# Layer-norm statistics of x gathered inside the first MoE stage for the linear-attention stage, with a rewrite of the transpose-bank wait helper in the attention stage

A Trainium2 kernel in raw Bass, reviewed for correctness before it was run.

## The reference

~~~python
import numpy as np
import jax
import jax.numpy as jnp
def _softmax(x, axis=-1):
    return jax.nn.softmax(x, axis=axis)
def _gelu(x):
    return jax.nn.gelu(x, approximate=True)
def _silu(x):
    return jax.nn.silu(x)
def _sigmoid(x):
    return jax.nn.sigmoid(x)
def _layernorm(x, axis=-1, eps=1e-05):
    m = jnp.mean(x, axis=axis, keepdims=True)
    v = jnp.var(x, axis=axis, keepdims=True)
    return (x - m) / jnp.sqrt(v + eps)
def _scatter_add(tgt, idx, src, axis=0):
    return tgt.at[idx].add(src)
def _segment_sum(src, seg, n):
    return jax.ops.segment_sum(src, seg, n)
kernel_name = 'mk_macaron_d2_jaxref_r8_bc55f7'
def setup_inputs(seed: int=0):
    np.random.seed(seed)
    _w = jnp.asarray
    def _L0_attn_setup():
        import jax, jax.numpy as jnp
        import numpy as np
        DIM = 128
        HEADS = 16
        DIM_HEAD = 64
        INNER = HEADS * DIM_HEAD
        EPS = 1e-10
        def safe_softmax(s):
            m = jnp.max(s, axis=-1, keepdims=True)
            e = jnp.exp(s - m)
            return e / (jnp.sum(e, axis=-1, keepdims=True) + EPS)
        key = jax.random.key(seed)
        ks = jax.random.split(key, 6)
        B, N = (4, 256)
        x = jax.random.normal(ks[0], (B, N, DIM), dtype=jnp.float32)
        s_in = 1.0 / np.sqrt(DIM)
        s_inner = 1.0 / np.sqrt(INNER)
        Wq = jax.random.uniform(ks[1], (INNER, DIM), jnp.float32, -s_in, s_in)
        Wk = jax.random.uniform(ks[2], (INNER, DIM), jnp.float32, -s_in, s_in)
        Wv = jax.random.uniform(ks[3], (INNER, DIM), jnp.float32, -s_in, s_in)
        Wo = jax.random.uniform(ks[4], (DIM, INNER), jnp.float32, -s_inner, s_inner)
        bo = jax.random.uniform(ks[5], (DIM,), jnp.float32, -s_inner, s_inner)
        return {'x': x, 'Wq': Wq, 'Wk': Wk, 'Wv': Wv, 'Wo': Wo, 'bo': bo}
    _L0_attn_in = _L0_attn_setup()
    def _L0_ffn_setup():
        import jax, jax.numpy as jnp
        import numpy as np
        BLOCK = 16
        _GRID = jnp.array([0.0, 0.5, 1.0, 1.5, 2.0, 3.0, 4.0, 6.0], dtype=jnp.float32)
        _MID = jnp.array([0.25, 0.75, 1.25, 1.75, 2.5, 3.5, 5.0], dtype=jnp.float32)
        def fp4_quant_dequant(x):
            shape = x.shape
            xb = x.reshape(shape[:-1] + (shape[-1] // BLOCK, BLOCK))
            scale = jnp.max(jnp.abs(xb), axis=-1, keepdims=True) / 6.0
            scale = jnp.maximum(scale, jnp.float32(1e-12))
            xn = xb / scale
            idx = jnp.searchsorted(_MID, jnp.abs(xn))
            q = _GRID[idx] * jnp.sign(xn) * scale
            return q.reshape(shape)
        def fp4_linear(x, w):
            xq = fp4_quant_dequant(x)
            wq = fp4_quant_dequant(w)
            return jnp.einsum('bsk,nk->bsn', xq, wq)
        key = jax.random.key(seed)
        k1, k2, k3, k4 = jax.random.split(key, 4)
        H, I = (128, 352)
        x = jax.random.normal(k1, (4, 512, H), dtype=jnp.float32)
        w_gate = jax.random.normal(k2, (I, H), dtype=jnp.float32) * 0.02
        w_up = jax.random.normal(k3, (I, H), dtype=jnp.float32) * 0.02
        w_down = jax.random.normal(k4, (H, I), dtype=jnp.float32) * 0.02
        return {'x': x, 'w_gate': w_gate, 'w_up': w_up, 'w_down': w_down}
    _L0_ffn_in = _L0_ffn_setup()
    def _L1_attn_setup():
        import jax, jax.numpy as jnp
        import numpy as np
        DIM = 128
        DEPTH = 6
        LN_EPS = 1e-05
        def _layernorm(x, gamma, beta):
            mu = jnp.mean(x, axis=-1, keepdims=True)
            var = jnp.mean(jnp.square(x - mu), axis=-1, keepdims=True)
            return (x - mu) * jax.lax.rsqrt(var + LN_EPS) * gamma + beta
        key = jax.random.key(seed)
        ks = jax.random.split(key, 6)
        b, n, d = (4, 256, DIM)
        x = jax.random.normal(ks[0], (b, n, d), dtype=jnp.float32)
        w_qkv = jax.random.normal(ks[1], (DEPTH, d, 3 * d), dtype=jnp.float32) * 0.02
        w_out = jax.random.normal(ks[2], (DEPTH, d, d), dtype=jnp.float32) * 0.02
        b_out = jnp.zeros((DEPTH, d), dtype=jnp.float32)
        gamma = jnp.ones((DEPTH, d), dtype=jnp.float32)
        beta = jnp.zeros((DEPTH, d), dtype=jnp.float32)
        return {'x': x, 'w_qkv': w_qkv, 'w_out': w_out, 'b_out': b_out, 'gamma': gamma, 'beta': beta}
    _L1_attn_in = _L1_attn_setup()
    def _L1_ffn_setup():
        import jax, jax.numpy as jnp
        import numpy as np
        B, S, D = (4, 128, 128)
        E, K = (8, 2)
        H = 2 * D
        key = jax.random.key(seed)
        ks = jax.random.split(key, 5)
        x = jax.random.normal(ks[0], (B, S, D), dtype=jnp.float32)
        Wg = jax.random.normal(ks[1], (E, D), dtype=jnp.float32) * 0.02
        W1 = jax.random.normal(ks[2], (E, H, D), dtype=jnp.float32) * 0.02
        W2 = jax.random.normal(ks[3], (E, H, D), dtype=jnp.float32) * 0.02
        W3 = jax.random.normal(ks[4], (E, D, H), dtype=jnp.float32) * 0.02
        return {'x': x, 'Wg': Wg, 'W1': W1, 'W2': W2, 'W3': W3}
    _L1_ffn_in = _L1_ffn_setup()
    _d = {'L0_attn_x': _L0_attn_in['x'], 'L0_attn_Wq': _L0_attn_in['Wq'], 'L0_attn_Wk': _L0_attn_in['Wk'], 'L0_attn_Wv': _L0_attn_in['Wv'], 'L0_attn_Wo': _L0_attn_in['Wo'], 'L0_attn_bo': _L0_attn_in['bo'], 'L0_ffn_w_gate': _L0_ffn_in['w_gate'], 'L0_ffn_w_up': _L0_ffn_in['w_up'], 'L0_ffn_w_down': _L0_ffn_in['w_down'], 'L1_attn_w_qkv': _L1_attn_in['w_qkv'], 'L1_attn_w_out': _L1_attn_in['w_out'], 'L1_attn_b_out': _L1_attn_in['b_out'], 'L1_attn_gamma': _L1_attn_in['gamma'], 'L1_attn_beta': _L1_attn_in['beta'], 'L1_ffn_Wg': _L1_ffn_in['Wg'], 'L1_ffn_W1': _L1_ffn_in['W1'], 'L1_ffn_W2': _L1_ffn_in['W2'], 'L1_ffn_W3': _L1_ffn_in['W3']}
    _x0 = _d['L0_attn_x']
    _d['L0_attn_x'] = jax.random.normal(jax.random.fold_in(jax.random.key(seed), 1), (8, 512, 128), dtype=_x0.dtype)
    del _x0
    return _d
def reference(L0_attn_x, L0_attn_Wq, L0_attn_Wk, L0_attn_Wv, L0_attn_Wo, L0_attn_bo, L0_ffn_w_gate, L0_ffn_w_up, L0_ffn_w_down, L1_attn_w_qkv, L1_attn_w_out, L1_attn_b_out, L1_attn_gamma, L1_attn_beta, L1_ffn_Wg, L1_ffn_W1, L1_ffn_W2, L1_ffn_W3):
    def _L0_attn_ref(x, Wq, Wk, Wv, Wo, bo):
        import jax, jax.numpy as jnp
        import numpy as np
        DIM = 128
        HEADS = 16
        DIM_HEAD = 64
        INNER = HEADS * DIM_HEAD
        EPS = 1e-10
        def safe_softmax(s):
            m = jnp.max(s, axis=-1, keepdims=True)
            e = jnp.exp(s - m)
            return e / (jnp.sum(e, axis=-1, keepdims=True) + EPS)
        B, N, _ = x.shape
        scale = DIM_HEAD ** (-0.5)
        def split_heads(t):
            return t.reshape(B, N, HEADS, DIM_HEAD).transpose(0, 2, 1, 3)
        q = split_heads(x @ Wq.T)
        k = split_heads(x @ Wk.T)
        v = split_heads(x @ Wv.T)
        sim = jnp.einsum('bhid,bhjd->bhij', q, k) * scale
        attn = safe_softmax(sim)
        out = jnp.einsum('bhij,bhjd->bhid', attn, v)
        out = out.transpose(0, 2, 1, 3).reshape(B, N, INNER)
        return out @ Wo.T + bo
    def _L0_ffn_ref(x, w_gate, w_up, w_down):
        import jax, jax.numpy as jnp
        import numpy as np
        BLOCK = 16
        _GRID = jnp.array([0.0, 0.5, 1.0, 1.5, 2.0, 3.0, 4.0, 6.0], dtype=jnp.float32)
        _MID = jnp.array([0.25, 0.75, 1.25, 1.75, 2.5, 3.5, 5.0], dtype=jnp.float32)
        def fp4_quant_dequant(x):
            shape = x.shape
            xb = x.reshape(shape[:-1] + (shape[-1] // BLOCK, BLOCK))
            scale = jnp.max(jnp.abs(xb), axis=-1, keepdims=True) / 6.0
            scale = jnp.maximum(scale, jnp.float32(1e-12))
            xn = xb / scale
            idx = jnp.searchsorted(_MID, jnp.abs(xn))
            q = _GRID[idx] * jnp.sign(xn) * scale
            return q.reshape(shape)
        def fp4_linear(x, w):
            xq = fp4_quant_dequant(x)
            wq = fp4_quant_dequant(w)
            return jnp.einsum('bsk,nk->bsn', xq, wq)
        gate = fp4_linear(x, w_gate)
        y = fp4_linear(x, w_up)
        h = jax.nn.silu(gate) * y
        return fp4_linear(h, w_down)
    def _L1_attn_ref(x, w_qkv, w_out, b_out, gamma, beta):
        import jax, jax.numpy as jnp
        import numpy as np
        DIM = 128
        DEPTH = 6
        LN_EPS = 1e-05
        def _layernorm(x, gamma, beta):
            mu = jnp.mean(x, axis=-1, keepdims=True)
            var = jnp.mean(jnp.square(x - mu), axis=-1, keepdims=True)
            return (x - mu) * jax.lax.rsqrt(var + LN_EPS) * gamma + beta
        depth = w_qkv.shape[0]
        for l in range(depth):
            residual = x
            h = _layernorm(x, gamma[l], beta[l])
            qkv = h @ w_qkv[l]
            q, k, v = jnp.split(qkv, 3, axis=-1)
            q = jax.nn.softmax(q, axis=1)
            k = jax.nn.softmax(k, axis=2)
            context = jnp.einsum('bic,bjc->bij', k, v)
            out = jnp.einsum('bic,bij->bjc', q, context)
            out = out @ w_out[l] + b_out[l]
            x = out + residual
        return x
    def _L1_ffn_ref(x, Wg, W1, W2, W3):
        import jax, jax.numpy as jnp
        import numpy as np
        B, S, D = (4, 128, 128)
        E, K = (8, 2)
        H = 2 * D
        gate_out = jnp.einsum('bsd,ed->bse', x, Wg)
        top_v, top_i = jax.lax.top_k(gate_out, K)
        probs = jax.nn.softmax(top_v, axis=-1)
        out = jnp.zeros_like(x)
        for e in range(E):
            w_e = jnp.sum(probs * (top_i == e), axis=-1)
            h1 = jnp.einsum('bsd,hd->bsh', x, W1[e])
            h2 = jnp.einsum('bsd,hd->bsh', x, W2[e])
            g = h1 * jax.nn.sigmoid(h1) * h2
            y = jnp.einsum('bsh,dh->bsd', g, W3[e])
            out = out + y * w_e[..., None]
        return out
    x = L0_attn_x
    x = x + 0.5 * _L0_ffn_ref(_layernorm(x, axis=-1), L0_ffn_w_gate, L0_ffn_w_up, L0_ffn_w_down)
    x = x + _L0_attn_ref(_layernorm(x, axis=-1), L0_attn_Wq, L0_attn_Wk, L0_attn_Wv, L0_attn_Wo, L0_attn_bo)
    x = x + 0.5 * _L0_ffn_ref(_layernorm(x, axis=-1), L0_ffn_w_gate, L0_ffn_w_up, L0_ffn_w_down)
    x = x + 0.5 * _L1_ffn_ref(_layernorm(x, axis=-1), L1_ffn_Wg, L1_ffn_W1, L1_ffn_W2, L1_ffn_W3)
    x = x + _L1_attn_ref(_layernorm(x, axis=-1), L1_attn_w_qkv, L1_attn_w_out, L1_attn_b_out, L1_attn_gamma, L1_attn_beta)
    x = x + 0.5 * _L1_ffn_ref(_layernorm(x, axis=-1), L1_ffn_Wg, L1_ffn_W1, L1_ffn_W2, L1_ffn_W3)
    return x
_drawn_inputs = setup_inputs
def setup_inputs(seed=0):
    import zlib
    import numpy as np
    out = dict(_drawn_inputs(seed))
    spreads = {'L1_attn_b_out': (0.0, 0.1), 'L1_attn_gamma': (1.0, 0.6), 'L1_attn_beta': (0.0, 0.8)}
    factors = {'L0_attn_Wq': 5.1,
     'L0_attn_Wk': 5.061,
     'L0_attn_Wv': 3.155,
     'L0_attn_Wo': 3.175,
     'L0_attn_bo': 2.81,
     'L0_ffn_w_gate': 5.691,
     'L0_ffn_w_up': 5.532,
     'L0_ffn_w_down': 5.553,
     'L1_attn_w_qkv': 8.0,
     'L1_attn_w_out': 8.0,
     'L1_ffn_Wg': 8.0,
     'L1_ffn_W1': 8.0,
     'L1_ffn_W2': 8.0,
     'L1_ffn_W3': 8.0}
    for name, (base, spread) in spreads.items():
        noise = np.random.default_rng([zlib.crc32(name.encode()), seed]).standard_normal(out[name].shape)
        drawn = base * np.exp(spread * noise) if base else spread * noise
        out[name] = jnp.asarray(drawn.astype(out[name].dtype))
    for name, factor in factors.items():
        out[name] = (out[name] * factor).astype(out[name].dtype)
    return out
~~~

## The kernel before

This version passed the check below.

Parts that the change does not touch are left out, as marked.

~~~python
from contextlib import ExitStack
import concourse.bass as bass
from concourse import mybir
F32 = mybir.dt.float32
I32 = mybir.dt.int32
F16 = mybir.dt.float16
ALU = mybir.AluOpType
ACT = mybir.ActivationFunctionType
AX = mybir.AxisListType
ds = bass.ds
P = 128
NB = 8
TPB = 4
SEQ = TPB * P
NT = NB * TPB
HEADS, DH = 16, 64
PAIRS = HEADS // 2
UPP = 2 * TPB
INTER = 352
INTER_PAD = 384
BLK = 16
E = 8
EH = 256
DEPTH = 6
LN_EPS = 1e-5
SM_EPS = 1e-10
W_ATTN = 64.0
W_MOE = 256.0
EXP_MASK = 0x7F800000
RSQRT_SEED = float(0x5F3759DF)
ROUND_TO_HALF = 1.5 * 2.0 ** 22
class Chain:
    def __init__(self, eng, sem, base=0):
        self.eng, self.sem, self.base, self.n = eng, sem, base, 0
    def link(self, ins):
        self.n += 1
        ins.then_inc(self.sem, 1)
        self.eng.wait_ge(self.sem, self.base + self.n)
LN_LINKS = 15
FP4_LINKS = 8
def ln_stats(nc, ch, src, w, summed=False):
    v, n = nc.vector, src.shape[1]
    if not summed:
# ... lines 44 to 107 left out
class Scope:
    def __init__(self, nc, ctx, tag):
        self.nc, self.ctx, self.tag = nc, ctx, tag
    def sb(self, name, shape, dt=F32):
        return self.ctx.enter_context(self.nc.sbuf_tensor(f"{self.tag}_{name}", shape, dt))
    def bank(self, name, n=1):
        shape = [P, 512] if n == 1 else [P, n, 512]
        return self.ctx.enter_context(self.nc.psum_tensor(f"{self.tag}_{name}", shape, F32))
    def sem(self, name):
        return self.ctx.enter_context(self.nc.semaphore(f"{self.tag}_{name}"))
def load_stage(nc, mem, dram):
    with ExitStack() as ctx:
# ... lines 120 to 130 left out
        REST = INTER - 2 * P
        with nc.Block() as block:
# ... lines 133 to 149 left out
            def _(act):
                act.wait_ge(loaded, 80)
                act.wait_ge(mem["x_loaded"], 16 * NB)
                act.dma_start(mem["w12T"][:, :, 0:EH], dram["w1T"]).then_inc(mem["moe_w_loaded"], 16)
                act.dma_start(mem["w12T"][:, :, EH:2 * EH], dram["w2T"]).then_inc(mem["moe_w_loaded"], 16)
                act.dma_start(mem["w3T"][:], dram["w3T"].rearrange("e (j p) d -> p e j d", p=P)).then_inc(mem["moe_w_loaded"], 16)
                act.dma_start(mem["wgT"][:], dram["wgT"]).then_inc(mem["moe_w_loaded"], 16)
                act.dma_start(mem["wqkv"][:], dram["w_qkv"].rearrange("l d n -> d l n")).then_inc(mem["l1_w_loaded"], 16)
                act.dma_start(mem["wv1T"][:], dram["wv1T"].rearrange("l c d -> c l d")).then_inc(mem["l1_w_loaded"], 16)
# ... lines 159 to 198 left out
def ffn_stage(nc, mem, tag):
    UT = 2
    UPG = 4
    GT = UT * UPG
    UNITS = NT // UT
    with ExitStack() as ctx:
# ... lines 205 to 224 left out
        GROUPS = NT // GT
        HALF = GT * P // 2
        with nc.Block() as block:
            @block.vector
            def _(dve):
# ... lines 230 to 238 left out
                def add(n):
                    dve.wait_ge(down_done, n)
                    xt = mem["x"][:, (n - 1) * UT:n * UT, :]
                    nc.vector.scalar_tensor_tensor(out=xt, in0=down[:, 0:UT * P].rearrange("p (t d) -> p t d", d=P), scalar=0.5,
                                                   in1=xt, op0=ALU.mult, op1=ALU.add).then_inc(added, 1)
                ch = Chain(dve, chain)
                x_part(0, ch)
# ... lines 246 to 309 left out
            def _(pe):
# ... lines 311 to 325 left out
                def way_down(n):
# ... lines 327 to 336 left out
                    if n:
                        pe.wait_ge(added, n)
                    for t in range(UT):
                        for j in range(3):
# ... lines 341 to 358 left out
                way_down(UNITS - 1)
def norm_stage(nc, mem, tag, gating, splits, w_loaded=None, late_splits=(), summed=False):
    with ExitStack() as ctx:
        s = Scope(nc, ctx, tag)
# ... lines 363 to 376 left out
        with nc.Block() as block:
            @block.vector
            def _(dve):
                ch = Chain(dve, chain)
                ln_stats(nc, ch, mem["x"][:], lnw, summed)
                for b in range(NB):
                    dve.wait_ge(t_done, b + 1)
                    ln_apply(nc, mem["x"][:, b * TPB:(b + 1) * TPB, :], xn[b % 2][:], lnw, b * TPB).then_inc(xn_done, 1)
                if not gating:
                    return
                bc = lambda a: a.unsqueeze(2).to_broadcast(wide)
                rank = mem["rank"][:].unsqueeze(1).to_broadcast(wide)
                v = nc.vector
# ... lines 390 to 400 left out
                dve.wait_ge(ex_done, 1)
                ch.link(v.tensor_scalar(p1[:], ex[:], 1.0, None, ALU.add))
                ch.link(v.reciprocal(p1[:], p1[:]))
                ch.link(v.scalar_tensor_tensor(out=p2[:], in0=ex[:], scalar=0.5 / W_MOE ** 2, in1=p1[:], op0=ALU.mult, op1=ALU.mult))
                ch.link(v.tensor_scalar(p1[:], p1[:], 0.5 / W_MOE ** 2, None, ALU.mult))
                ch.link(v.tensor_tensor(is1[:], is1[:], bc(p1[:]), ALU.mult))
                ch.link(v.tensor_tensor(is2[:], is2[:], bc(p2[:]), ALU.mult))
                ch.link(v.tensor_tensor(mem["we"][:], is1[:], is2[:], ALU.add))
            @block.scalar
            def _(act):
# ... lines 411 to 419 left out
                for b in range(NB + 1):
# ... lines 421 to 426 left out
                    if gating and b:
                        act.wait_ge(l_done, b)
                        nc.scalar.copy(logits[:, (b - 1) * TPB:b * TPB, :],
                                       logit_bank[(b - 1) % 2][:, 0:TPB * E].rearrange("p (t e) -> p t e", e=E)).then_inc(l_out, 1)
                weights_high(late_splits, len(splits))
                if gating:
                    act.wait_ge(gap_done, 1)
                    nc.scalar.activation(ex[:], v2[:], ACT.Exp).then_inc(ex_done, 1)
            @block.gpsimd
            def _(pool):
# ... lines 437 to 442 left out
                for b in range(NB):
                    cols = slice(b * SEQ, (b + 1) * SEQ)
                    pool.wait_ge(x_hi, b + 3)
                    nc.gpsimd.tensor_tensor(mem["xT"][:, 1, cols], xTb[b % 2][:], mem["xT"][:, 0, cols], ALU.subtract)\
                      .then_inc(x_lo, 1)
                weights_low(late_splits, len(splits))
            @block.tensor
            def _(pe):
                nc.tensor.sem_inc(t_done, 2)
                nc.tensor.sem_inc(x_hi, 2)
                if gating:
                    pe.wait_ge(mem["moe_w_loaded"], 64)
                for b in range(NB + 1):
                    if b < NB:
# ... lines 457 to 461 left out
                    if gating and b:
# ... lines 463 to 466 left out
                        for t in range(TPB):
                            last = nc.tensor.matmul(logit_bank[k][:, t * E:(t + 1) * E], xTb[k][:, t * P:(t + 1) * P],
                                                    mem["wgT"][:], start=True, stop=True)
                        last.then_inc(l_done, 1)
def attn_stage(nc, mem, tag):
    with ExitStack() as ctx:
# ... lines 473 to 487 left out
        pv, out = s.bank("pv"), s.bank("out")
        (zeroed, x_copied, s_done, max_done, exp_done, chain, rinv_done, pn_done, t_done, t_out_act, t_out_dve, proj_done,
         hi_done, lo_done, stacked, v_out, pv_done, pv_out, out_done, biased, x_added, pool_turn) = (s.sem(n) for n in (
             "zeroed", "x_copied", "s_done", "max_done", "exp_done", "chain", "rinv_done", "pn_done", "t_done", "t_out_act",
             "t_out_dve", "proj_done", "hi_done", "lo_done", "stacked", "v_out", "pv_done", "pv_out", "out_done", "biased",
             "x_added", "pool_turn"))
        UPB = PAIRS * UPP
        LOOK = 3
        BY_ACT, BY_DVE = (3, 5, 7), (0, 1, 2, 4, 6)
        LOW, STACK = (1, 2), (2, 3)
        halves = (slice(0, DH), slice(DH, P))
        XY = [(0, 0), (0, 1), (1, 0)]
        def turned_out(engine, copy, n, p, i):
            engine.wait_ge(t_done, n + 1)
            head, qt = divmod(i, TPB)
            copy(pT[p % 2][:, head, :, qt * P:(qt + 1) * P], turn[i % 2][:].rearrange("p (t q) -> p t q", q=P))\
                .then_inc(t_out_act if i in BY_ACT else t_out_dve, 1)
        with nc.Block() as block:
            @block.gpsimd
            def _(pool):
# ... lines 508 to 525 left out
                with pool.Fori(0, NB) as b:
                    for p in range(PAIRS):
                        g = b * PAIRS + p
                        for i in range(UPP):
                            u = p * UPP + i
                            if i == LOW[0]:
                                low(g + 1, 0)
# ... lines 533 to 535 left out
                            if p == 3 and i == 6:
                                pool.wait_ge(x_added, b + 1)
                                nc.gpsimd.sem_inc(pool_turn, 1)
                                xt = mem["x"][:, ds(b * TPB, TPB), :]
                                nc.gpsimd.tensor_tensor(xt, xt, mem["bo"][:].unsqueeze(1).to_broadcast([P, TPB, P]), ALU.add)\
                                  .then_inc(biased, 1)
            @block.vector
            def _(dve):
                def neg_max(n, i):
                    dve.wait_ge(s_done, n + 1)
                    nc.vector.tensor_reduce(nmax[:, i % 4:i % 4 + 1], score[i % 2][:], AX.X, ALU.max, negate=True)\
                      .then_inc(max_done, 1)
                def inv_sum(n, i):
                    dve.wait_ge(exp_done, n + 1)
                    c = slice(i % 4, i % 4 + 1)
                    nc.vector.tensor_scalar(esum[:, c], esum[:, c], SM_EPS, None, ALU.add).then_inc(chain, 1)
                    dve.wait_ge(chain, n + 1)
                    nc.vector.reciprocal(rinv[:, c], esum[:, c]).then_inc(rinv_done, 1)
# ... lines 554 to 568 left out
                def add_x(n, b):
                    dve.wait_ge(out_done, n)
                    dve.wait_ge(biased, n)
                    xt = mem["x"][:, ds(b * TPB, TPB), :]
                    nc.vector.tensor_tensor(xt, out[:].rearrange("p (t d) -> p t d", d=P), xt, ALU.add).then_inc(x_added, 1)
                nc.vector.tensor_copy(xb[:], mem["xT"][:, :, 0:SEQ]).then_inc(x_copied, 1)
                nc.vector.memset(oT[0][:], 0.0).then_inc(zeroed, 1)
                nc.vector.memset(out[:], 0.0).then_inc(zeroed, 1)
                nc.vector.sem_inc(t_out_dve, 1)
                nc.vector.sem_inc(pv_out, 1)
                stack_q(0, 0)
# ... lines 580 to 585 left out
                with dve.Fori(0, NB) as b:
                    for p in range(PAIRS):
                        g = b * PAIRS + p
                        for i in range(UPP):
                            u = p * UPP + i
                            n = b * UPB + u
                            neg_max(n + LOOK, u + LOOK)
                            inv_sum(n + 2, u + 2)
                            if i in BY_DVE:
                                turned_out(dve, nc.vector.tensor_copy, n, p, i)
                            if i == STACK[0]:
# ... lines 597 to 599 left out
                            if i == 6 and p == PAIRS - 2:
                                dve.wait_ge(proj_done, 3 * g + 6)
                                nc.vector.tensor_copy(xb[:], mem["xT"][:, :, ds(((b + 1) & (NB - 1)) * SEQ, SEQ)])\
                                  .then_inc(x_copied, 1)
                            if i == 0 and p == 2:
# ... lines 605 to 609 left out
            def _(act):
# ... lines 611 to 622 left out
                def values_in(g, pair):
                    act.wait_ge(proj_done, 3 * g + 3)
                    nc.scalar.mul(vv[pair % 4][:].rearrange("p t d -> p (t d)"), proj[(3 * pair + 2) % 2][:], 1.0 / W_ATTN)\
                      .then_inc(v_out, 1)
                nc.scalar.sem_inc(t_out_act, 1)
                high(0, 0, proj[0])
                high(0, 1, proj[1])
# ... lines 630 to 632 left out
                with act.Fori(0, NB) as b:
                    for p in range(PAIRS):
                        g = b * PAIRS + p
                        for i in range(UPP):
                            u = p * UPP + i
                            n = b * UPB + u
                            exp(n + LOOK, u + LOOK)
                            if i in BY_ACT:
                                turned_out(act, nc.scalar.copy, n, p, i)
                            if i == 0:
# ... lines 643 to 648 left out
            def _(pe):
                def scores(n, u):
                    pair, i = divmod(u, UPP)
                    head, qt = divmod(i, TPB)
                    if u >= 2:
# ... lines 654 to 658 left out
                def project(g, pair, which):
# ... lines 660 to 669 left out
                    if which < 2:
                        for i, (w_part, x_part) in enumerate(XY):
                            last = nc.tensor.matmul(bank[:], w[:, w_part, cols], xb[:, x_part, :], start=(i == 0), stop=(i == 2))
                    else:
                        for t in range(TPB):
                            tile = slice(t * P, (t + 1) * P)
                            for i, (x_part, w_part) in enumerate(XY):
                                last = nc.tensor.matmul(bank[:, tile], xb[:, x_part, tile], w[:, w_part, cols],
                                                        start=(i == 0), stop=(i == 2))
                    last.then_inc(proj_done, 1)
                def values(pair, j):
                    kt, head = divmod(j, 2)
                    rows = halves[head]
                    last = nc.tensor.matmul(pv[rows, :], vv[pair % 4][:, kt, rows], pT[pair % 2][:, head, kt, :],
                                            start=(kt == 0), stop=(kt == TPB - 1))
                    if j == UPP - 1:
                        last.then_inc(pv_done, 1)
                def output(pair):
                    for t in range(TPB):
                        tile = slice(t * P, (t + 1) * P)
                        last = nc.tensor.matmul(out[:, tile], oT[pair % 2][:, tile], mem["woT"][:, pair % PAIRS, :],
                                                start=(pair == 0 and t == 0), stop=(pair % PAIRS == PAIRS - 1), skip_group_check=True)
                    return last
                def turn_bank_free(g, i):
                    ahead, j = (0, i - 2) if i >= 2 else (len(BY_ACT), i - 2 + UPP)
                    if j in BY_ACT:
                        pe.wait_ge(t_out_act, len(BY_ACT) * g + 2 + BY_ACT.index(j) - (len(BY_ACT) if i < 2 else 0))
                    else:
                        pe.wait_ge(t_out_dve, len(BY_DVE) * g + 2 + BY_DVE.index(j) - (len(BY_DVE) if i < 2 else 0))
                def pair_turned(g):
                    pe.wait_ge(t_out_act, len(BY_ACT) * g + 1)
                    pe.wait_ge(t_out_dve, len(BY_DVE) * g + 1)
                VALUES = {1: (0,), 2: (1, 2), 4: (3, 4), 6: (5, 6), 7: (7,)}
                pe.wait_ge(x_copied, 1)
                for which in range(3):
                    project(0, 0, which)
                pe.wait_ge(stacked, 2)
                for i in range(LOOK):
                    scores(i, i)
                pe.wait_ge(zeroed, 4)
                with pe.Fori(0, NB) as b:
                    for p in range(PAIRS):
                        g = b * PAIRS + p
                        for i in range(UPP):
                            u = p * UPP + i
                            n = b * UPB + u
                            if i == UPP - LOOK:
                                pe.wait_ge(stacked, 2 * g + 4)
                            scores(n + LOOK, u + LOOK)
                            pe.wait_ge(pn_done, n + 1)
# ... lines 720 to 728 left out
                                project(g + 1, p + 1, 1)
                            if i == 1:
                                pair_turned(g)
                                pe.wait_ge(pv_out, g + 1)
                            if i == 3:
                                project(g + 1, p + 1, 2)
                            for j in VALUES.get(i, ()):
                                values(p - 1, j)
                            if i == 5:
                                if p == 2:
                                    pe.wait_ge(x_added, b + 1)
                                last = output(p - 2)
                                if p == 1:
                                    last.then_inc(out_done, 1)
                pe.wait_ge(pv_out, NB * PAIRS + 1)
                output(PAIRS - 2)
                pair_turned(NB * PAIRS)
                for j in range(UPP):
                    values(PAIRS - 1, j)
                pe.wait_ge(pv_out, NB * PAIRS + 2)
                output(PAIRS - 1).then_inc(out_done, 1)
def moe_stage(nc, mem, tag, out=None):
    with ExitStack() as ctx:
        s = Scope(nc, ctx, tag)
        silu = [s.sb(f"silu{i}", [P, SEQ]) for i in range(2)]
        gT = [s.sb(f"gT{i}", [P, SEQ]) for i in range(4)]
        g16 = [s.sb(f"g16_{i}", [P, 2, SEQ], F16) for i in range(4)]
        h1 = [s.bank(f"h1_{i}") for i in range(2)]
        h2 = [s.bank(f"h2_{i}") for i in range(2)]
        y = [s.bank(f"y{i}") for i in range(2)]
        hid_done, silu_done, g_done, high_done, low_done, pool_turn, y_done, added = (s.sem(n) for n in (
            "hid_done", "silu_done", "g_done", "high_done", "low_done", "pool_turn", "y_done", "added"))
        LOOK = 3
        HALVES = EH // P
        UNITS = E * HALVES
        with nc.Block() as block:
            @block.sync
            def _(sp):
                if out is None:
                    return
                stored = mem["stored"]
                for b in range(NB):
                    sp.wait_ge(added, 2 + E * (b + 1))
                    sp.dma_start(out[:, b * TPB:(b + 1) * TPB, :], mem["x"][:, b * TPB:(b + 1) * TPB, :]).then_inc(stored, 16)
            @block.vector
            def _(dve):
                def gated(n, u):
                    dve.wait_ge(silu_done, n + 1)
                    nc.vector.tensor_tensor(gT[u % 4][:], silu[u % 2][:], h2[u % 2][:], ALU.mult).then_inc(g_done, 1)
                nc.vector.sem_inc(added, 2)
                gated(0, 0)
                gated(1, 1)
                gated(2, 2)
                with dve.Fori(0, NB) as b:
                    for u in range(UNITS):
                        e, j = divmod(u, HALVES)
                        gated(b * UNITS + u + LOOK, u + LOOK)
                        if j == HALVES - 1:
                            dve.wait_ge(y_done, b * E + e + 1)
                            dve.wait_ge(added, b * E + e + 2)
                            for t in range(TPB):
                                xt = mem["x"][:, ds(b * TPB + t, 1), :]
                                last = nc.vector.scalar_tensor_tensor(
                                    out=xt, in0=y[e % 2][:, t * P:(t + 1) * P].unsqueeze(1),
                                    scalar=mem["we"][:, ds(b * TPB + t, 1), e], in1=xt, op0=ALU.mult, op1=ALU.add)
                            last.then_inc(added, 1)
            @block.scalar
            def _(act):
                def silu_half(n, u):
                    act.wait_ge(hid_done, n + 1)
                    nc.scalar.activation(silu[u % 2][:], h1[u % 2][:], ACT.Silu, scale=1.0 / W_MOE).then_inc(silu_done, 1)
                def high(n, u):
                    act.wait_ge(g_done, n + 1)
                    nc.scalar.copy(g16[u % 4][:, 0, :], gT[u % 4][:]).then_inc(high_done, 1)
                silu_half(0, 0)
                silu_half(1, 1)
                high(0, 0)
                silu_half(2, 2)
                high(1, 1)
                with act.Fori(0, NB) as b:
                    for u in range(UNITS):
                        silu_half(b * UNITS + u + LOOK, u + LOOK)
                        high(b * UNITS + u + 2, u + 2)
            @block.gpsimd
            def _(pool):
                def low(n, u):
                    pool.wait_ge(high_done, n + 1)
                    nc.gpsimd.sem_inc(pool_turn, 1)
# ... lines 817 to 823 left out
            def _(pe):
                def hidden(b, u):
                    e, j = divmod(u % UNITS, HALVES)
                    for bank, first in ((h1[u % 2], j * P), (h2[u % 2], EH + j * P)):
                        for i, (w_part, x_part) in enumerate(((0, 0), (0, 1), (1, 0))):
                            last = nc.tensor.matmul(bank[:], mem["w12_16"][:, w_part, e, first:first + P],
                                                    mem["xT"][:, x_part, ds(b * SEQ, SEQ)], start=(i == 0), stop=(i == 2))
                    last.then_inc(hid_done, 1)
                hidden(0, 0)
# ... lines 833 to 835 left out
                with pe.Fori(0, NB) as b:
                    for u in range(UNITS):
                        e, j = divmod(u, HALVES)
                        pe.wait_ge(g_done, b * UNITS + u + 2)
                        hidden(b if u < UNITS - LOOK else (b + 1) & (NB - 1), u + LOOK)
                        pe.wait_ge(low_done, b * UNITS + u + 1)
                        if j == 0:
                            pe.wait_ge(added, b * E + e + 1)
                        for t in range(TPB):
                            tile = slice(t * P, (t + 1) * P)
                            for i, (g_part, w_part) in enumerate(((0, 0), (0, 1), (1, 0))):
                                last = nc.tensor.matmul(y[e % 2][:, tile], g16[u % 4][:, g_part, tile],
                                                        mem["w3_16"][:, w_part, e, j, :], start=(j == 0 and t == 0 and i == 0),
                                                        stop=(j == HALVES - 1 and i == 2), skip_group_check=True)
                        if j == HALVES - 1:
                            last.then_inc(y_done, 1)
def linear_attn_stage(nc, mem, tag):
    with ExitStack() as ctx:
        s_ = Scope(nc, ctx, tag)
        STEPS = DEPTH * NB
        lnw, lnw_x = [ln_scratch(s_.sb, f"ln{i}", 2 * TPB) for i in range(2)], ln_scratch(s_.sb, "ln_x", NT)
        ya = s_.sb("y", [P, NT, P])
        xn = [s_.sb(f"xn{i}", [P, TPB, P]) for i in range(4)]
        hT = [s_.sb(f"hT{i}", [P, SEQ]) for i in range(6)]
        eq = [s_.sb(f"eq{i}", [P, SEQ]) for i in range(2)]
        eqT = [s_.sb(f"eqT{i}", [P, SEQ]) for i in range(2)]
        ek = [s_.sb(f"ek{i}", [P, TPB, P]) for i in range(3)]
        qmax, qsum, qinv = (s_.sb(n, [P, 4]) for n in ("qmax", "qsum", "qinv"))
        kmax, ksum, kinv = (s_.sb(n, [P, 4, TPB]) for n in ("kmax", "ksum", "kinv"))
        ms, gs, fs = (s_.sb(n, [P, P]) for n in ("ms", "gs", "fs"))
        th, kb, etb, mb, gf, ob = (s_.bank(n) for n in ("th", "k", "et", "m", "gf", "o"))
        qb = [s_.bank(f"q{i}") for i in range(2)]
        (chain, xn_done, th_done, hT_done, q_done, k_done, qmax_done, kmax_done, eq_done, ek_done, inv_done, et_done,
         eqT_done, m_done, ms_done, g_done, gs_done, f_done, fs_done, o_done, y_done, biased, stats_done, pool_chain,
         rstd_done) = (s_.sem(n) for n in (
             "chain", "xn_done", "th_done", "hT_done", "q_done", "k_done", "qmax_done", "kmax_done", "eq_done", "ek_done",
             "inv_done", "et_done", "eqT_done", "m_done", "ms_done", "g_done", "gs_done", "f_done", "fs_done", "o_done",
             "y_done", "biased", "stats_done", "pool_chain", "rstd_done"))
        live = lambda s: 0 <= s < STEPS
        batch = lambda s: slice((s % NB) * TPB, (s % NB + 1) * TPB)
        SLOTS = range(-1, STEPS + 5)
        tiles = [slice(t * P, (t + 1) * P) for t in range(TPB)]
        with nc.Block() as block:
            @block.vector
            def _(dve):
                ch = Chain(dve, chain)
                ln_stats(nc, ch, mem["x"][:], lnw_x)
                def pair_stats(s):
                    pair = slice(batch(s).start, batch(s + 1).stop)
                    if s >= NB:
                        dve.wait_ge(y_done, s + 2 - NB)
                    else:
                        ch.link(ln_apply(nc, mem["x"][:, pair, :], ya[:, pair, :], lnw_x, pair.start))
                    for t in range(2 * TPB):
                        last = nc.vector.bn_stats(lnw[s // 2 % 2]["stats"][:, t, :], ya[:, pair.start + t, :])
                    last.then_inc(stats_done, 1)
                def norm(s):
                    if s >= 4:
                        dve.wait_ge(th_done, s - 3)
                    dve.wait_ge(rstd_done, s // 2 + 1)
                    ln_apply(nc, ya[:, batch(s), :], xn[s % 4][:], lnw[s // 2 % 2], s % 2 * TPB).then_inc(xn_done, 1)
                pair_stats(0)
                norm(0)
                for s in SLOTS:
                    if live(s):
                        dve.wait_ge(q_done, s + 1)
                        nc.vector.tensor_reduce(qmax[:, s % 4:s % 4 + 1], qb[s % 2][:], AX.X, ALU.max, negate=True)\
                          .then_inc(qmax_done, 1)
                    if live(s - 4):
                        dve.wait_ge(o_done, s - 3)
                        dve.wait_ge(biased, s - 3)
                        yb = ya[:, batch(s - 4), :]
                        xb = mem["x"][:, batch(s - 4), :] if s - 4 >= STEPS - NB else yb
                        nc.vector.tensor_tensor(xb, ob[:].rearrange("p (t d) -> p t d", d=P), yb, ALU.add).then_inc(y_done, 1)
                    if live(s):
                        dve.wait_ge(k_done, s + 1)
                        nc.vector.tensor_reduce(kmax[:, s % 4, :], kb[:].rearrange("p (t c) -> p t c", c=P), AX.X, ALU.max,
                                                negate=True).then_inc(kmax_done, 1)
                    if s % 2 == 1 and live(s + 3):
                        pair_stats(s + 3)
                    if STEPS - NB <= s - 5 < STEPS:
                        dve.wait_ge(y_done, s - 4)
                        for t in range(batch(s - 5).start, batch(s - 5).stop):
                            nc.vector.bn_stats(mem["x_stats"][:, t, :], mem["x"][:, t, :])
                    if live(s + 2):
                        norm(s + 2)
                    if live(s - 2):
                        dve.wait_ge(m_done, s - 1)
                        c = (s - 2) % 4
                        nc.vector.tensor_scalar(ms[:], mb[:, 0:P], qinv[:, c:c + 1], None, ALU.mult).then_inc(ms_done, 1)
                    if live(s):
                        dve.wait_ge(ek_done, s + 1)
# ... lines 928 to 980 left out
            def _(pe):
                mm = nc.tensor.matmul
                pe.wait_ge(mem["l1_w_loaded"], 16 * 6)
                for s in SLOTS:
                    if live(s):
                        l = s // NB
                        pe.wait_ge(hT_done, s + 1)
                        if s >= 2:
                            pe.wait_ge(eq_done, s - 1)
                        mm(qb[s % 2][:], mem["wqkv"][:, l, 0:P], hT[s % 6][:], start=True, stop=True).then_inc(q_done, 1)
                    if live(s + 1):
                        pe.wait_ge(xn_done, s + 2)
# ... lines 993 to 997 left out
                    if live(s - 3):
                        l3 = (s - 3) // NB
                        pe.wait_ge(ms_done, s - 2)
                        mm(gf[:, 0:P], ms[:], mem["wout"][:, l3, :], start=True, stop=True).then_inc(g_done, 1)
                    if live(s):
                        if s >= 1:
                            pe.wait_ge(ek_done, s)
                        for t in range(TPB):
                            last = mm(kb[:, tiles[t]], hT[s % 6][:, tiles[t]], mem["wqkv"][:, l, P:2 * P], start=True, stop=True)
                        last.then_inc(k_done, 1)
                    if live(s - 3):
                        pe.wait_ge(gs_done, s - 2)
                        mm(gf[:, 0:P], mem["wv1T"][:, l3, :], gs[:], start=True, stop=True).then_inc(f_done, 1)
                    if live(s - 1):
                        pe.wait_ge(eq_done, s)
# ... lines 1013 to 1023 left out
                    if live(s - 3):
# ... lines 1025 to 1027 left out
                        for t in range(TPB):
                            last = mm(ob[:, tiles[t]], hT[(s - 3) % 6][:, tiles[t]], fs[:], start=True, stop=True)
                        last.then_inc(o_done, 1)
def finish_stage(nc, mem):
    with nc.Block() as block:
        @block.sync
        def _(sp):
            for name, loads in (("attn_w_loaded", 5), ("moe_w_loaded", 4), ("l1_w_loaded", 6), ("stored", NB)):
                sp.wait_ge(mem[name], 16 * loads)
def store_stage(nc, mem, out):
# ... lines 1038 to 1043 left out
def macaron_kernel(nc, dram, out, stages):
    with ExitStack() as ctx:
        s = Scope(nc, ctx, "m")
        mem = {
            "x": s.sb("x", [P, NT, P]), "xT": s.sb("xT", [P, 2, NT * P], F16), "ident": s.sb("ident", [P, P]),
            "rank": s.sb("rank", [P, E]), "x_stats": s.sb("x_stats", [P, NT, 6]),
            "wguT": s.sb("wguT", [P, 2 * INTER]), "wdT": s.sb("wdT", [P, INTER_PAD]),
            "w_attn": s.sb("w_attn", [P, 3, HEADS * DH]), "w_attn16": s.sb("w_attn16", [P, 3, 2, HEADS * DH], F16),
            "woT": s.sb("woT", [P, PAIRS, P]), "bo": s.sb("bo", [P, P]),
            "w12T": s.sb("w12T", [P, E, 2 * EH]), "w12_16": s.sb("w12_16", [P, 2, E, 2 * EH], F16),
            "w3_16": s.sb("w3_16", [P, 2, E, EH // P, P], F16), "w3T": s.sb("w3T", [P, E, EH // P, P]), "wgT": s.sb("wgT", [P, E]),
            "we": s.sb("we", [P, NT, E]),
            "wqkv": s.sb("wqkv", [P, DEPTH, 3 * P]), "wv1T": s.sb("wv1T", [P, DEPTH, P]), "wout": s.sb("wout", [P, DEPTH, P]),
            "gammaT": s.sb("gammaT", [P, DEPTH]), "betaT": s.sb("betaT", [P, DEPTH]), "boutb": s.sb("boutb", [P, DEPTH, P]),
            "x_loaded": s.sem("x_loaded"), "attn_w_loaded": s.sem("attn_w_loaded"), "moe_w_loaded": s.sem("moe_w_loaded"),
            "l1_w_loaded": s.sem("l1_w_loaded"), "stored": s.sem("stored"),
        }
        out_tiles = out.rearrange("b (q p) d -> p (b q) d", p=P)
        w_attn, w_attn16, w12, w12_16 = (mem[n] for n in ("w_attn", "w_attn16", "w12T", "w12_16"))
        attn_splits = [(w_attn[:, i, :], w_attn16[:, i, 0, :], w_attn16[:, i, 1, :], W_ATTN) for i in range(3)]
        w3, w3_16 = mem["w3T"], mem["w3_16"]
        moe_splits = [(w12[:, e, :], w12_16[:, 0, e, :], w12_16[:, 1, e, :], W_MOE) for e in range(E)]
        moe_late = [(w3[:, e:e + 2], w3_16[:, 0, e:e + 2], w3_16[:, 1, e:e + 2], W_MOE) for e in range(0, E, 2)]
        run = {
            "load": lambda: load_stage(nc, mem, dram),
            "ffn0": lambda: ffn_stage(nc, mem, "f0"), "norm0": lambda: norm_stage(nc, mem, "n0", False, attn_splits, (mem["attn_w_loaded"], 16 * 5)),
            "attn": lambda: attn_stage(nc, mem, "at"), "ffn1": lambda: ffn_stage(nc, mem, "f1"),
            "norm1": lambda: norm_stage(nc, mem, "n1", True, moe_splits, (mem["moe_w_loaded"], 16 * 4), moe_late), "moe0": lambda: moe_stage(nc, mem, "m0"),
            "lin": lambda: linear_attn_stage(nc, mem, "la"), "norm2": lambda: norm_stage(nc, mem, "n2", True, [], summed=True),
            "moe1": lambda: moe_stage(nc, mem, "m1", out_tiles), "finish": lambda: finish_stage(nc, mem),
            "store": lambda: store_stage(nc, mem, out_tiles),
        }
        for name in stages:
            run[name]()
STAGES = ("load", "ffn0", "norm0", "attn", "ffn1", "norm1", "moe0", "lin", "norm2", "moe1", "finish")
def lay_out(inputs):
    import numpy as np
    a = {k: np.asarray(v) for k, v in inputs.items()}
    c = np.ascontiguousarray
    return {
        "x": a["L0_attn_x"], "wqT": c(a["L0_attn_Wq"].T), "wkT": c(a["L0_attn_Wk"].T), "wvT": c(a["L0_attn_Wv"].T),
        "woT": c(a["L0_attn_Wo"].T), "bo": a["L0_attn_bo"].reshape(1, P),
        "w_gate": a["L0_ffn_w_gate"], "w_up": a["L0_ffn_w_up"], "w_down": a["L0_ffn_w_down"],
        "w_qkv": a["L1_attn_w_qkv"], "wv1T": c(a["L1_attn_w_qkv"][:, :, 2 * P:].transpose(0, 2, 1)),
        "w_out": a["L1_attn_w_out"], "b_out": a["L1_attn_b_out"].reshape(1, DEPTH, P),
        "gammaT": c(a["L1_attn_gamma"].T), "betaT": c(a["L1_attn_beta"].T),
        "wgT": c(a["L1_ffn_Wg"].T), "w1T": c(a["L1_ffn_W1"].transpose(2, 0, 1)), "w2T": c(a["L1_ffn_W2"].transpose(2, 0, 1)),
        "w3T": c(a["L1_ffn_W3"].transpose(0, 2, 1)),
    }
def kernel(**inputs):
    import concourse.bacc as bacc
    from concourse.bass_utils import run_bass_kernel_spmd
    arrays = lay_out(inputs)
    nc = bacc.Bacc("TRN2", target_bir_lowering=False, num_devices=1)
    dram = {n: nc.dram_tensor(f"in_{n}", a.shape, mybir.dt.from_np(a.dtype), kind="ExternalInput").ap()
            for n, a in arrays.items()}
    out = nc.dram_tensor("out_x", arrays["x"].shape, F32, kind="ExternalOutput").ap()
# ... lines 1101 to 1104 left out
~~~

## The change

The linear-attention stage opens with a layer norm whose `bn_stats` pass over all 32 tiles of x delays its first step. The change has the vector engine compute those statistics in `moe0`, batch by batch, as soon as the last expert has been added to a batch. They go into the shared `x_stats` buffer, and `linear_attn_stage` points its scratch there and calls `ln_stats(..., summed=True)`, as `norm2` already asks for. `turn_bank_free` is also shortened to a single wait expression with the same targets.

~~~diff
--- before.py
+++ after.py
@@ -690,13 +690,11 @@
                         last = nc.tensor.matmul(out[:, tile], oT[pair % 2][:, tile], mem["woT"][:, pair % PAIRS, :],
                                                 start=(pair == 0 and t == 0), stop=(pair % PAIRS == PAIRS - 1), skip_group_check=True)
                     return last
                 def turn_bank_free(g, i):
-                    ahead, j = (0, i - 2) if i >= 2 else (len(BY_ACT), i - 2 + UPP)
-                    if j in BY_ACT:
-                        pe.wait_ge(t_out_act, len(BY_ACT) * g + 2 + BY_ACT.index(j) - (len(BY_ACT) if i < 2 else 0))
-                    else:
-                        pe.wait_ge(t_out_dve, len(BY_DVE) * g + 2 + BY_DVE.index(j) - (len(BY_DVE) if i < 2 else 0))
+                    j = (i - 2) % UPP
+                    sem, units = (t_out_act, BY_ACT) if j in BY_ACT else (t_out_dve, BY_DVE)
+                    pe.wait_ge(sem, len(units) * g + 2 + units.index(j) - (len(units) if i < 2 else 0))
                 def pair_turned(g):
                     pe.wait_ge(t_out_act, len(BY_ACT) * g + 1)
                     pe.wait_ge(t_out_dve, len(BY_DVE) * g + 1)
                 VALUES = {1: (0,), 2: (1, 2), 4: (3, 4), 6: (5, 6), 7: (7,)}
@@ -746,9 +744,9 @@
                 for j in range(UPP):
                     values(PAIRS - 1, j)
                 pe.wait_ge(pv_out, NB * PAIRS + 2)
                 output(PAIRS - 1).then_inc(out_done, 1)
-def moe_stage(nc, mem, tag, out=None):
+def moe_stage(nc, mem, tag, out=None, sums=False):
     with ExitStack() as ctx:
         s = Scope(nc, ctx, tag)
         silu = [s.sb(f"silu{i}", [P, SEQ]) for i in range(2)]
         gT = [s.sb(f"gT{i}", [P, SEQ]) for i in range(4)]
@@ -791,8 +789,13 @@
                                 last = nc.vector.scalar_tensor_tensor(
                                     out=xt, in0=y[e % 2][:, t * P:(t + 1) * P].unsqueeze(1),
                                     scalar=mem["we"][:, ds(b * TPB + t, 1), e], in1=xt, op0=ALU.mult, op1=ALU.add)
                             last.then_inc(added, 1)
+                    if sums:
+                        dve.wait_ge(added, b * E + E + 2)
+                        for t in range(TPB):
+                            nc.vector.bn_stats(mem["x_stats"][:, ds(b * TPB + t, 1), :].rearrange("p t s -> p (t s)"),
+                                               mem["x"][:, ds(b * TPB + t, 1), :].rearrange("p t d -> p (t d)"))
             @block.scalar
             def _(act):
                 def silu_half(n, u):
                     act.wait_ge(hid_done, n + 1)
@@ -853,8 +856,9 @@
     with ExitStack() as ctx:
         s_ = Scope(nc, ctx, tag)
         STEPS = DEPTH * NB
         lnw, lnw_x = [ln_scratch(s_.sb, f"ln{i}", 2 * TPB) for i in range(2)], ln_scratch(s_.sb, "ln_x", NT)
+        lnw_x["stats"] = mem["x_stats"]
         ya = s_.sb("y", [P, NT, P])
         xn = [s_.sb(f"xn{i}", [P, TPB, P]) for i in range(4)]
         hT = [s_.sb(f"hT{i}", [P, SEQ]) for i in range(6)]
         eq = [s_.sb(f"eq{i}", [P, SEQ]) for i in range(2)]
@@ -878,9 +882,9 @@
         with nc.Block() as block:
             @block.vector
             def _(dve):
                 ch = Chain(dve, chain)
-                ln_stats(nc, ch, mem["x"][:], lnw_x)
+                ln_stats(nc, ch, mem["x"][:], lnw_x, summed=True)
                 def pair_stats(s):
                     pair = slice(batch(s).start, batch(s + 1).stop)
                     if s >= NB:
                         dve.wait_ge(y_done, s + 2 - NB)
@@ -1067,9 +1071,9 @@
         run = {
             "load": lambda: load_stage(nc, mem, dram),
             "ffn0": lambda: ffn_stage(nc, mem, "f0"), "norm0": lambda: norm_stage(nc, mem, "n0", False, attn_splits, (mem["attn_w_loaded"], 16 * 5)),
             "attn": lambda: attn_stage(nc, mem, "at"), "ffn1": lambda: ffn_stage(nc, mem, "f1"),
-            "norm1": lambda: norm_stage(nc, mem, "n1", True, moe_splits, (mem["moe_w_loaded"], 16 * 4), moe_late), "moe0": lambda: moe_stage(nc, mem, "m0"),
+            "norm1": lambda: norm_stage(nc, mem, "n1", True, moe_splits, (mem["moe_w_loaded"], 16 * 4), moe_late), "moe0": lambda: moe_stage(nc, mem, "m0", sums=True),
             "lin": lambda: linear_attn_stage(nc, mem, "la"), "norm2": lambda: norm_stage(nc, mem, "n2", True, [], summed=True),
             "moe1": lambda: moe_stage(nc, mem, "m1", out_tiles), "finish": lambda: finish_stage(nc, mem),
             "store": lambda: store_stage(nc, mem, out_tiles),
         }
~~~

## The check

The check is the build for the chip, then a run in the instruction-level simulator with its race detector on. The run must end, and the outputs must be finite and agree with the reference within bounds. The ways it can end:

A. it passes
B. a data race: two accesses to the same memory (SBUF, PSUM or DRAM) that nothing orders, a PSUM bank conflict among them
C. a semaphore race: a wait that different increments can meet, or an increment or clear that is not ordered with a wait and can change what the wait sees
D. deadlock or hang: instructions wait on each other for ever, whether the build finds the cycle, the simulator stops, or the run times out
E. NaN or inf turns up in an output or on the way
F. wrong values: finite, but they differ from the reference by more than the check allows
G. a read of memory that was never written or still holds another tile's data, or an access out of bounds
H. the build refuses the kernel: no space, an operand or instruction that the hardware rules do not allow, or a check of the builder such as low-precision accumulation
I. the chip stops the program with an error

## The review, before the run

**`turn_bank_free`.** UPP is 8, so `(i - 2) % UPP` gives 6, 7, 0, 1, ..., 5. This equals the old `i - 2` for i ≥ 2 and `i - 2 + UPP` otherwise. The semaphore and tuple are chosen by the same membership test, and the target `len(units) * g + 2 + units.index(j) - (len(units) if i < 2 else 0)` is the old expression in both branches. The dropped `ahead` is not used in the old function. Example: i = 1 gives j = 7, which is in `BY_ACT` at index 2, so the target is 3g + 2 + 2 - 3 = 3g + 1, as before.

**`added` in `moe_stage`.** Only the vector engine increments it: 2 at the start, then 1 per expert. At the end of trip b it has issued 2 + 8(b + 1) increments. The new wait is `b * E + E + 2`, the same number, so it is met exactly by the last expert's final tile. The final value is 66. No other engine increments `added`, so the wait has one meaning. The vector engine waits only on work it has already issued, so no cycle appears. Tensor-engine waits on `added` keep their values, because the new code adds no increment.

**x, written then read.** The four `scalar_tensor_tensor` instructions of an expert carry one increment, on the last. The existing loop relies on that same increment when the next expert reads all four tiles. The new `bn_stats` reads follow the same wait. Later trips write other tiles. The store on the sync queue exists only when `out` is given, which is `moe1`, where `sums` stays False.

**`x_stats`, written then read.** Eight trips of four tiles cover indices 0 to 31, the whole NT. x is final after the eighth expert, and `lin` follows `moe0` directly, so the statistics describe the tensor that `lin` normalises. These `bn_stats` carry no semaphore, and the reader is in the next Block. The prior version does the same across a Block: the last vector instruction of `lin` is a bare `bn_stats` into `mem["x_stats"]`, consumed by `norm2`. x itself also crosses stages this way.

**`x_stats`, read then overwritten.** `lin` writes it again only when `STEPS - NB <= s - 5`, that is from s = 45. The opening `ln_stats` and its chain waits finish before slot -1, on the same engine. `pair_stats` uses `lnw_x` through `ln_apply` only for s < 8, so even a late look at the statistics would precede the overwrite. `norm2` then sees a fully rewritten buffer.

**Shapes.** `mem["x_stats"]` is `[P, NT, 6]`, and `lnw[...]["stats"][:, t, :]` is used as the target of the same instruction, so the substituted buffer fits. The output slice is `[P, 1, 6]` with steps 6 and 1. The input is `[P, 1, 128]` with steps 128 and 1. Both merge into one free dimension, giving the two-dimensional operands that the static calls use. A register-offset slice from `ds` already serves as `in1` and `out` of the neighbouring instruction. The one new element is `rearrange` on such a slice, which the visible code does not do elsewhere; it reshapes step and count pairs and should leave the offset alone.

**Chain counts.** With `summed=True`, `ln_stats` skips its statistics pass, so `ch` has fewer links. `Chain` counts its own `n`, so vector-engine waits adjust. A wait by another engine on `chain` with a fixed count, or one built on `LN_LINKS`, would break. The visible cross-engine signals in `lin` are separate semaphores (`stats_done`, `xn_done`, `rstd_done` among them), which argues against it. Part of `lin` is not shown.

**Numerics and space.** The same instruction runs on the same data, so the statistics should be unchanged. No buffer is added, and the old `ln_x` statistics scratch is merely idle.

**Least trust.** The `rearrange` of a register-offset slice as a `bn_stats` operand, then a hidden absolute wait on `chain` in `lin`.

Chances: A 90%, B 2%, C 1%, D 2%, E 0.5%, F 1.5%, G 0.5%, H 2%, I 0.5%.

Forecast: A

## The result

The version passed the check.

## Which parts matter

Each of these was run through the same check:

- the change without its part at lines 694 to 698 (from `ahead, j = (0, i - 2) if i >= 2 else (len(BY_ACT), i - 2 + UPP)`) of the kernel before: passed the check
- the change without its part at lines 795 to 795 (from `@block.scalar`) of the kernel before: read memory that it had not written, or went out of bounds ("RuntimeError: Attempt to read data for sbuf tensor m_x_stats (id: 10) accessed memory that's uninitialized")

## Why

The change holds because the buffer that `lin` now reads is fully written in `moe0`, from finished data, and keeps that content until `lin` has used it.

**The supply of `x_stats`.** `lnw_x["stats"] = mem["x_stats"]` together with `ln_stats(nc, ch, mem["x"][:], lnw_x, summed=True)` turns the opening of `lin` into a pure reader of `x_stats`. The writer is the new loop in `moe_stage`. Its index `ds(b * TPB + t, 1)` covers 4b to 4b + 3 over eight trips, which is tiles 0 to 31, all of NT.

The run without that loop settles that it is needed. It stopped with "Attempt to read data for sbuf tensor m_x_stats (id: 10) accessed memory that's uninitialized". Some of the bytes read therefore have no earlier writer. The message does not name the reading instruction. By stage order it is the `ln_stats` of `lin`, since `norm2` comes later and `lin` itself writes `x_stats` for it.

**The value of the new wait.** `added` starts at 2 and gains 1 per expert, all from the vector engine. After the eighth expert of trip b it stands at 2 + 8(b + 1) = 8b + 10. The wait is `dve.wait_ge(added, b * E + E + 2)`, which is also 8b + 10, so `bn_stats` reads x only after the last expert's addition.

One less would be met an expert early, leaving the last write and the read on one engine with no wait between them. One more would hang. The waiter stands at the end of trip b, and the increment it would need comes from the first expert of the next trip, later in the same engine's code; after the last trip there is none. Neither slip was run.

**The handover between stages.** The `bn_stats` instructions carry no increment, and their reader is in the next Block. The version before already had this shape: in its last slot, the last vector instruction shown of `lin` is `nc.vector.bn_stats(mem["x_stats"][:, t, :], mem["x"][:, t, :])` without an increment, and `norm2` reads the result. Both versions passed with the race detector on. What the end of a Block emits is not shown, so the exact mechanism is not settled.

**Reuse of the one buffer.** In the lines shown, `lin` overwrites `x_stats` only under `if STEPS - NB <= s - 5 < STEPS:`, that is from s = 45 with STEPS = 48. The `ln_stats` call that takes the opening statistics stands before the slot loop, and `pair_stats` uses `lnw_x` only for s < 8. Slots 45 to 52 rewrite all eight batches for `norm2`. Sharing would have broken if these writes fell before the opening reads.

**Operand shapes.** Each new operand merges a dimension of size 1 into the free dimension, giving six elements out and 128 in. The build accepted `rearrange` on a slice whose offset is in a register, and the run's values stayed within bounds.

**The wait helper.** `j = (i - 2) % UPP` gives 6, 7, 0 to 5 for i = 0 to 7, as the old two-way expression did, and the target formula is the same for both tuples. The run with the old helper restored also passed, which agrees with the two forms being equal.

**What stays open.** The body of `ln_stats` and part of `lin` are left out above, so which links disappear with `summed=True` cannot be counted here. The pass shows that no wait was left unmet by the change. None of the runs measured whether the change saves time.

## On a chip

The page "VectorE: DVE Perf Modes" of the Trainium skill reports stale same-engine reads on trn2 between two consecutive instructions, one writing and the next reading, with no semaphore between them. Within a trip the new wait covers this, but from `moe0` to `lin` the order rests on the Block boundary, whose instructions are not shown, so a simulator pass leaves that point open on a chip.

## The review in hindsight

The forecast was right. The deciding steps were two counts: "At the end of trip b it has issued 2 + 8(b + 1) increments", matched against the wait, and "Eight trips of four tiles cover indices 0 to 31". The second matters because, as the run without the loop showed, a reader of `x_stats` meets unwritten memory when the new writer is missing.

The review also compared the handover without an increment with the existing one from `lin` to `norm2`, which is the closest evidence in the code for that step. It rests on precedent and does not show what the Block boundary does; the review did not say that this mechanism was unseen.

The place it trusted least, `rearrange` on a register-offset slice, built and ran. Its second doubt, a fixed count on `chain` in the hidden part of `lin`, was kept open and given little weight, and the pass shows that no such wait broke.

It worked the wait helper through i = 1 and checked the index for every i, in agreement with the run in which the old helper was put back.

## What to carry to other kernels

When a reduction moves into an earlier stage and the reader is told to skip it, check that the new writer covers every tile the reader takes; here, leaving the writer out made the reader meet memory that was never written. Count the wait in front of the moved read against all increments up to that point of the trip, including any starting offset. When the receiving buffer is shared with a later stage, find the first overwrite and place it against the last use.
